# A change to a kernel

A Trainium2 kernel in Tile for eight cores. Each change is traced through the code before it is run; then its result is given, and at the end why.

## The inputs

From the reference program:

~~~python
kernel_name = 'mk_macaron_d1_jaxref_r4_ecf8da'
~~~

The reference program's inputs, by name, type and shape, before any split over the cores:

~~~text
L0_attn_x: bfloat16 [2, 1024, 512]
L0_attn_w_q: bfloat16 [512, 512]
L0_attn_w_k: bfloat16 [512, 512]
L0_attn_w_v: bfloat16 [512, 512]
L0_attn_w_o: bfloat16 [512, 512]
L0_ffn_weight: bfloat16 [512, 512]
L0_ffn_bias: bfloat16 [512]
L0_ffn_ln_gamma: bfloat16 [512]
L0_ffn_ln_beta: bfloat16 [512]
~~~

## The kernel

This version passes the check below.

~~~python
import numpy as np
import ml_dtypes
import concourse.bass as bass
import concourse.tile as tile
from concourse import mybir
from concourse.libnrt import ArmIdentity
from concourse.kernels.custom_comms.operand import get_peer_info
BF = mybir.dt.bfloat16
F32 = mybir.dt.float32
I16 = mybir.dt.int16
I32 = mybir.dt.int32
AF = mybir.ActivationFunctionType
AL = mybir.AluOpType
AX = mybir.AxisListType
ET = mybir.EngineType
SHIFT = 35.0
L_LO = 1e-25
L_HI = 1e33
SCALE = float(1.0 / np.sqrt(32.0))
def input_shard_spec():
    heads = (("core_b", "hbm"), None)
    return {
        "L0_attn_x": ("core_a", None, None),
        "L0_attn_w_q": heads,
        "L0_attn_w_k": heads,
        "L0_attn_w_v": heads,
    }
def _constants():
    ident = np.eye(128, dtype=np.float32)
    rot = np.zeros((128, 128), np.float32)
    for p in range(128):
        if p % 32 < 16:
            rot[p + 16, p] = -1.0
        else:
            rot[p - 16, p] = 1.0
    t = np.arange(1024, dtype=np.float32)
    inv = (1.0 / 10000.0 ** (np.arange(0, 32, 2, dtype=np.float32) / np.float32(32))).astype(np.float32)
    fr = np.outer(t, inv)
    emb = np.concatenate([fr, fr], -1)
    cos = np.tile(np.cos(emb).T, (4, 1))
    sin = np.tile(np.sin(emb).T, (4, 1))
    bf = ml_dtypes.bfloat16
    return (
        np.concatenate([ident, rot], 1).astype(bf),
        np.concatenate([cos, sin], 1).astype(np.float32),
    )
_BY = {}
for _k in range(128):
    _a = ArmIdentity(_k, n=128)
    _BY[_a.logical] = _a
def _peer(arm, r):
    dst = _BY[arm.logical - arm.logical % 8 + r].pa
    return get_peer_info(arm.pa, dst)
def kernel(tc, ins, outs):
    nc = tc.nc
    ident_np, trig_np = _constants()
    cst_d = nc.inline_tensor(ident_np, name="cst_tab")
    trig_d = nc.inline_tensor(trig_np, name="trig_tab")
    x_d = ins["L0_attn_x"][0]
    out_d = outs[0]
    with (
        tc.sbuf_pool(name="cpool", bufs=1) as cp,
        tc.sbuf_pool(name="wpool", bufs=1) as wp,
        tc.sbuf_pool(name="stat", bufs=4) as sp,
        tc.sbuf_pool(name="work", bufs=3) as wk,
        tc.sbuf_pool(name="probs", bufs=4) as pb,
        tc.psum_pool(name="psum", bufs=2) as pp,
    ):
        gat = [cp.tile([128, 4, 4, 128], BF, name=f"gat{t}") for t in range(2)]
        PW = [128, 64, 64]
        crecv = [cp.tile([128, 4, PW[p]], BF, name=f"crecv{p}") for p in range(3)]
        yrecv = [cp.tile([PW[p], 8, 512], BF, name=f"yrecv{p}") for p in range(3)]
        frecv = cp.tile([1, 8, 16], F32, name="frecv")
        crecv_x = cp.tile([128, 4, 256], BF, name="crecv_x")
        yrecv_x = cp.tile([128, 8, 2, 512], BF, name="yrecv_x")
        pid = nc.sync.partition_id()
        with tc.collective(
            replica_groups=[list(range(8))],
            shared_outs=[b[:] for b in (*gat, *crecv, *yrecv, frecv, crecv_x, yrecv_x)],
            sems=15,
        ) as cc:
            g_sem, c_sem, y_sem = cc.sems[0:2], cc.sems[2:5], (cc.sems[5:7], cc.sems[7:9], cc.sems[9:11])
            f_sem, cx_sem, yx_sem = cc.sems[11], cc.sems[12], cc.sems[13:15]
            def group_send(jobs, with_flag=False):
                total, ftotal = set(), set()
                for arm in tc.SwitchCoreId([ET.Pool], n=128):
                    me = arm.logical % 8
                    g = me // 4 * 4
                    for dst_of, src_of, sem, _ in jobs:
                        inc = 0
                        for d in (1, 2, 3, 0):
                            r = g + (me % 4 + d) % 4
                            info = _peer(arm, r)
                            cc.remote_dma(
                                dst_of(me % 4), src_of(r % 4), remote_sem=sem,
                                pid=info.peer_pid, routing_id=info.peer_routing_id,
                                dma_engine_mask=info.peer_dma_mask,
                            )
                            inc += bin(info.peer_dma_mask).count("1")
                        total.add(inc)
                    if with_flag:
                        finc = 0
                        for r in range(8):
                            info = _peer(arm, r)
                            cc.remote_dma(
                                frecv[:, me, :], flag[:], remote_sem=f_sem, pid=info.peer_pid,
                                routing_id=info.peer_routing_id, dma_engine_mask=info.peer_dma_mask,
                            )
                            finc += bin(_peer(_BY[arm.logical - me + r], me).peer_dma_mask).count("1")
                        ftotal.add(finc)
                assert len(total) == 1, total
                inc = total.pop()
                for k, (_, _, sem, bufs) in enumerate(jobs):
                    cc.wait_inc(sem, inc, acquire=bufs, expected_ns=2200)
                if with_flag:
                    assert len(ftotal) == 1, ftotal
                    cc.wait_inc(f_sem, ftotal.pop(), acquire=[frecv[:]], expected_ns=2200)
            region = tc.manual_schedule(engines={ET.PE, ET.Activation, ET.DVE})
            region.__enter__()
            wf = wp.tile([128, 4, 512], BF, name="wf")
            wv_ = ins["L0_ffn_weight"].rearrange("(o p) f -> p o f", p=128)
            cst = cp.tile([128, 256], BF, name="cst")
            nc.scalar.dma_start(out=wf[:, 0:2, :], in_=wv_[:, 0:2, :])
            nc.scalar.dma_start(out=wf[:, 2:4, :], in_=wv_[:, 2:4, :])
            nc.scalar.dma_start(out=cst[:], in_=cst_d[:, :])
            nc.scalar.preload_act_table_set("natural_log_exp_and_others")
            xs = cp.tile([128, 2, 512], BF, name="xs")
            j = pid % 4
            nc.sync.dma_start(out=xs[:, 0, :], in_=x_d[bass.ds(j * 128, 128), :])
            nc.sync.dma_start(out=xs[0:64, 1, :], in_=x_d[bass.ds(j * 64 + 512, 64), :])
            nc.sync.dma_start(out=xs[64:128, 1, :], in_=x_d[bass.ds(j * 64 + 768, 64), :])
            gb = cp.tile([8, 128], BF, name="gb")
            nc.sync.dma_start(out=gb[0:4, :], in_=ins["L0_ffn_ln_gamma"].rearrange("(a p) -> a p", p=128))
            nc.sync.dma_start(out=gb[4:8, :], in_=ins["L0_ffn_ln_beta"].rearrange("(a p) -> a p", p=128))
            brow0 = cp.tile([1, 512], BF, name="brow0")
            nc.sync.dma_start(out=brow0[:], in_=ins["L0_ffn_bias"].rearrange("(a p) -> a p", a=1))
            wqkv = wp.tile([128, 3, 512], BF, name="wqkv")
            for i, n in enumerate(("L0_attn_w_k", "L0_attn_w_q", "L0_attn_w_v")):
                nc.sync.dma_start(out=wqkv[:, i, :], in_=ins[n][:, :])
            trig = cp.tile([128, 2, 1024], F32, name="trig")
            tv = trig_d[:, :].rearrange("p (a t) -> p a t", a=2)
            for c in range(2):
                nc.sync.dma_start(out=trig[:, :, 512 * c : 512 * c + 512], in_=tv[:, :, 512 * c : 512 * c + 512])
            wo = wp.tile([128, 4, 512], BF, name="wo")
            nc.sync.dma_start(out=wo[:], in_=ins["L0_attn_w_o"].rearrange("(o p) f -> p o f", p=128))
            ident = cst[:, 0:128]
            rot = cst[:, 128:256]
            ones_f = cp.tile([128, 128], F32, name="ones_f")
            nc.vector.memset(ones_f[:], 1.0)
            ones_b = cp.tile([128, 128], BF, name="ones_b")
            nc.vector.memset(ones_b[:], 1.0)
            warm = cp.tile([128, 512], BF, name="warm_rhs")
            nc.vector.memset(warm[:], 0.0)
            eps2 = cp.tile([128, 1], F32, name="eps2")
            nc.vector.memset(eps2[:], 1e-10)
            eps1 = cp.tile([128, 1], F32, name="eps1")
            nc.vector.memset(eps1[:], 1e-5)
            nshift = cp.tile([128, 1], F32, name="nshift")
            nc.vector.memset(nshift[:], -SHIFT)
            mrow = cp.tile([128, 2, 128], BF, name="mrow")
            nc.gpsimd.memset(mrow[:], 0.0)
            nc.gpsimd.memset(mrow[:, 0, 64:128], 1.0)
            nc.gpsimd.memset(mrow[:, 1, 0:64], -1.0e30)
            vaug = cp.tile([128, 8, 4, 33], BF, name="vaug")
            nc.gpsimd.memset(vaug[:, :, :, 32:33], 1.0)
            def ln_stats(src, scale, eps):
                n = src.shape[0]
                st = sp.tile([n, 6], F32, name="st", tag=f"st{n}")
                mv = sp.tile([n, 2], F32, name="mv", tag=f"mv{n}")
                nc.vector.bn_stats(st[:], src)
                nc.vector.bn_aggr(mv[:], st[:])
                return rstd(mv, scale, eps)
            def rstd(mv, scale, eps):
                n = mv.shape[0]
                lnv = sp.tile([n, 1], F32, name="lnv", tag=f"lnv{n}")
                rs = sp.tile([n, 1], F32, name="rs", tag=f"rs{n}")
                nc.scalar.activation(lnv[:], mv[:, 1:2], AF.Ln, bias=eps[0:n], scale=scale)
                nc.scalar.activation(rs[:], lnv[:], AF.Exp, scale=-0.5)
                return mv, rs
            def dummy(n, where=None):
                if where is None:
                    where = pp.tile([128, 512], F32, name="warm", tag="big")[:]
                for _ in range(n):
                    nc.tensor.matmul(where, ones_b[:], warm[:], start=True, stop=True)
            def normed(src, mv, rs, tag):
                n = src.shape[0]
                xn = wk.tile([n, 512], BF, name="xn", tag=f"{tag}{n}", bufs=2)
                nc.vector.tensor_scalar(
                    out=xn[:], in0=src, scalar1=mv[:, 0:1], scalar2=rs[:], op0=AL.subtract, op1=AL.mult
                )
                return xn
            def transposed(xn, tag="m"):
                n = xn.shape[0]
                ps = pp.tile([128, 4, n], BF, name="t_ps", tag=tag)
                for ft in range(4):
                    nc.tensor.transpose(ps[:, ft, :], xn[:, ft * 128 : ft * 128 + 128], ident[0:n, 0:n])
                return ps
            asum = cp.tile([128, 3], F32, name="asum")
            junk = [wk.tile([128, 1024], BF, name=f"junk{i}", tag=f"junk{i}", bufs=1) for i in range(2)]
            wt_ps = []
            def w_transposes(os_):
                for o in os_:
                    for ft in range(4):
                        nc.tensor.transpose(
                            wt_ps[ft // 2][:, ft % 2, o * 128 : o * 128 + 128],
                            wf[:, o, ft * 128 : ft * 128 + 128], ident,
                        )
            def xt_evac(xt_ps):
                xt = wk.tile([128, 4, 128], BF, name="xt", tag="xt", bufs=2)
                for ft in range(4):
                    nc.scalar.activation(
                        xt[:, ft, :], xt_ps[:, ft, :], AF.Identity, scale=gcol[:, ft : ft + 1],
                        bias=gcol[:, 4 + ft : 5 + ft],
                    )
                return xt
            def ffn1(t, xt):
                for ft in range(4):
                    nc.tensor.matmul(ys[t][:], xt[:, ft, :], wt[:, ft, :], start=False, stop=(ft == 3))
            wti = wp.tile([128, 4, 512], I16, name="wti")
            wt = wp.tile([128, 4, 512], BF, name="wt")
            wtg = wp.tile([128, 4, 512], BF, name="wtg")
            wT = wp.tile([128, 3, 4, 128], BF, name="wT")
            wR = wp.tile([128, 2, 4, 128], BF, name="wR")
            x1 = cp.tile([128, 2, 512], BF, name="x1")
            xn2t = [cp.tile([128, 4, 128], BF, name=f"xn2t{t}") for t in range(2)]
            g_job = [
                (lambda s, t=t: gat[t][:, s], lambda r, t=t: xn2t[t][:], g_sem[t], [gat[t][:]]) for t in range(2)
            ]
            def rotated(i):
                src = wT[:, i].rearrange("p f (h a k) -> p (f h) a k", a=2, k=16)
                dst = wR[:, i].rearrange("p f (h a k) -> p (f h) a k", a=2, k=16)
                nc.vector.tensor_scalar(
                    out=dst[:, :, 0, :], in0=src[:, :, 1, :], scalar1=-1.0, scalar2=None, op0=AL.mult
                )
                nc.vector.tensor_copy(dst[:, :, 1, :], src[:, :, 0, :])
            ys = [pp.tile([128, 512], F32, name="y", tag="o") for _ in range(2)]
            spare = ys[1][:]
            dummy(7, spare)
            wt_ps += [pp.tile([128, 2, 512], BF, name="wt_ps", tag="big") for _ in range(2)]
            nc.scalar.activation(
                junk[0][:], wf[:, 0:2, :].rearrange("p a f -> p (a f)"), AF.Abs, accum_out=asum[:, 0:1]
            )
            nc.scalar.activation(junk[1][:, 0:512], wf[:, 2, :], AF.Abs, accum_out=asum[:, 1:2])
            nc.vector.tensor_reduce(
                out=asum[:, 2:3], in_=wf[:, 3, :], axis=AX.X, op=AL.add, apply_absolute_value=True
            )
            w_transposes((0, 1))
            mv0, rs0 = ln_stats(xs[:, 0, :], 1.0 + 1e-5, eps2)
            tot = pp.tile([128, 4], F32, name="tot", tag="m")
            nc.tensor.matmul(tot[:, 0:3], ones_f[:], asum[:], start=True, stop=True)
            w_transposes((2, 3))
            winv = cp.tile([128, 3], F32, name="winv")
            nc.vector.tensor_reduce(out=winv[:, 2:3], in_=tot[:, 0:3], axis=AX.X, op=AL.add)
            nc.vector.tensor_scalar(
                out=winv[:, 0:1], in0=winv[:, 2:3], scalar1=float(1.0 / (512 * 512)), scalar2=1e-5,
                op0=AL.mult, op1=AL.add,
            )
            nc.vector.reciprocal(winv[:, 1:2], winv[:, 0:1])
            gb_ps = pp.tile([128, 8], BF, name="gb_ps", tag="m")
            nc.tensor.transpose(gb_ps[:], gb[:], cst[0:8, 0:8])
            nc.tensor.matmul(ys[0][:], ident, xs[:, 0, :], start=True, stop=False)
            for ft in range(2, 4):
                nc.scalar.activation(wti[:, ft, :], wt_ps[1][:, ft % 2, :], AF.Copy, scale=winv[:, 1:2])
            xn = normed(xs[:, 0, :], mv0, rs0, "xn")
            for ft in range(2):
                nc.vector.tensor_scalar(
                    out=wti[:, ft, :], in0=wt_ps[0][:, ft, :], scalar1=winv[:, 1:2], scalar2=None, op0=AL.mult,
                )
            brow = cp.tile([1, 512], BF, name="brow")
            nc.vector.tensor_scalar(out=brow[:], in0=brow0[:], scalar1=0.5, scalar2=None, op0=AL.mult)
            gcol = cp.tile([128, 8], F32, name="gcol")
            nc.vector.tensor_scalar(out=gcol[:], in0=gb_ps[:], scalar1=0.5, scalar2=None, op0=AL.mult)
            dummy(1, spare)
            xt_ps = transposed(xn)
            dummy(4, spare)
            nc.tensor.matmul(ys[0][:], ones_b[0:1, :], brow[:], start=False, stop=False)
            for ft in range(4):
                nc.vector.tensor_scalar(
                    out=wt[:, ft, :], in0=wti[:, ft, :], scalar1=-1.0, scalar2=1.0, op0=AL.max, op1=AL.min
                )
            xt = xt_evac(xt_ps)
            w_ps = [transposed(wqkv[:, i, :], "big") for i in range(2)]
            dummy(1, spare)
            for ft in range(4):
                nc.tensor.matmul(ys[0][:], xt[:, ft, :], wt[:, ft, :], start=False, stop=(ft == 3))
            mv1, rs1 = ln_stats(xs[:, 1, :], 1.0 + 1e-5, eps2)
            nc.scalar.copy(wT[:, 0], w_ps[0][:])
            mv2, rs2 = ln_stats(ys[0][:], 1.0, eps1)
            xn = normed(xs[:, 1, :], mv1, rs1, "xn")
            dummy(5, spare)
            xt_ps = transposed(xn)
            xt = xt_evac(xt_ps)
            rotated(0)
            xn2 = normed(ys[0][:], mv2, rs2, "xn2")
            dummy(2, spare)
            xt2_ps = transposed(xn2)
            nc.vector.tensor_copy(xn2t[0][:], xt2_ps[:])
            group_send(g_job[0:1])
            nc.scalar.copy(wT[:, 1], w_ps[1][:])
            nc.tensor.matmul(ys[1][:], ident, xs[:, 1, :], start=True, stop=False)
            nc.tensor.matmul(ys[1][:], ones_b[0:1, :], brow[:], start=False, stop=False)
            ffn1(1, xt)
            w_psv = transposed(wqkv[:, 2, :], "m")
            nc.scalar.copy(wT[:, 2], w_psv[:])
            rotated(1)
            mv3, rs3 = ln_stats(ys[1][:], 1.0, eps1)
            nc.scalar.copy(x1[:, 0, :], ys[0][:])
            xn2 = normed(ys[1][:], mv3, rs3, "xn2")
            brow2 = cp.tile([33, 512], BF, name="brow2")
            nc.gpsimd.memset(brow2[:], 0.0)
            woT = wp.tile([128, 4, 512], BF, name="woT")
            def prep_wo(half):
                w_ps = pp.tile([128, 2, 512], BF, name="wo_ps", tag="m")
                for o in range(4):
                    for f in range(2):
                        ft = 2 * half + f
                        nc.tensor.transpose(
                            w_ps[:, f, o * 128 : o * 128 + 128], wo[:, o, ft * 128 : ft * 128 + 128], ident
                        )
                nc.scalar.copy(woT[:, 2 * half : 2 * half + 2, :], w_ps[:])
            prep_wo(0)
            def send_tile1():
                xt2_ps = transposed(xn2)
                nc.scalar.copy(xn2t[1][:], xt2_ps[:])
                group_send(g_job[1:2])
                prep_wo(1)
                nc.scalar.copy(x1[:, 1, :], ys[1][:])
            def prep_weight():
                for ft in range(4):
                    nc.vector.tensor_scalar(
                        out=wtg[:, ft, :], in0=wt[:, ft, :], scalar1=gcol[:, ft : ft + 1], scalar2=None, op0=AL.mult
                    )
            def prep_bias():
                bcol = cp.tile([128, 4], BF, name="bcol")
                nc.vector.tensor_copy(bcol[:], gcol[:, 4:8])
                b_ps = pp.tile([1, 512], F32, name="b_ps", tag="m")
                nc.tensor.matmul(b_ps[:], ones_b[0:1, 0:1], brow[:], start=True, stop=False)
                for ft in range(4):
                    nc.tensor.matmul(b_ps[:], bcol[:, ft : ft + 1], wt[:, ft, :], start=False, stop=(ft == 3))
                nc.vector.tensor_copy(brow2[0:1, :], b_ps[:])
                nc.vector.tensor_tensor(out=brow2[32:33, :], in0=b_ps[:], in1=brow2[0:1, :], op=AL.subtract)
            qk = [cp.tile([128, 1024], BF, name="kT"), cp.tile([128, 1024], BF, name="qT")]
            kT, qT = qk
            pend = {}
            def proj(which, g):
                ps = pp.tile([128, 2, 256], F32, name="pj", tag="m" if g else "big")
                for a, w in enumerate((wT,) if g else (wT, wR)):
                    for ft in range(4):
                        if g < 2:
                            tok = gat[0][:, 2 * g : 2 * g + 2, ft, :]
                        else:
                            tok = gat[1][:, :, ft, 64 * (g - 2) : 64 * (g - 2) + 64]
                        nc.tensor.matmul(ps[:, a, :], w[:, which, ft, :], tok, start=(ft == 0), stop=(ft == 3))
                if g:
                    sb = wk.tile([128, 256], BF, name="pj_sb", tag="pj_sb")
                    if g == 1:
                        nc.scalar.copy(sb[:], ps[:, 0, :])
                    else:
                        nc.vector.tensor_copy(sb[:], ps[:, 0, :])
                    pend[which, g] = (ps, sb)
                else:
                    pend[which, g] = (ps, None)
            def rope(which, g):
                ps, sb = pend.pop((which, g))
                cs = slice(256 * g, 256 * g + 256)
                if sb is not None:
                    nc.tensor.matmul(ps[:, 1, :], rot, sb[:], start=True, stop=True)
                tmp = wk.tile([128, 2, 256], F32, name="tmp", tag="tmp")
                nc.vector.tensor_tensor(out=tmp[:], in0=ps[:, 0:2, :], in1=trig[:, :, cs], op=AL.mult)
                eng = nc.gpsimd if which == 0 else nc.vector
                eng.tensor_tensor(out=qk[which][:, cs], in0=tmp[:, 0, :], in1=tmp[:, 1, :], op=AL.add)
            def vproj(g):
                ps = pp.tile([128, 2, 128], F32, name="vps", tag="o" if g < 2 else "m")
                for k in range(2):
                    for ft in range(4):
                        if g < 2:
                            nc.tensor.matmul(
                                ps[:, k, :], gat[0][:, 2 * g + k, ft, :], wT[:, 2, ft, :],
                                start=(ft == 0), stop=(ft == 3),
                            )
                            continue
                        for b in range(2):
                            nc.tensor.matmul(
                                ps[64 * b : 64 * b + 64, k, :],
                                gat[1][:, 2 * k + b, ft, 64 * (g - 2) : 64 * (g - 2) + 64],
                                wT[:, 2, ft, :], start=(ft == 0), stop=(ft == 3),
                            )
                out = vaug[:, 2 * g : 2 * g + 2, :, 0:32]
                src = ps[:].rearrange("p k (h d) -> p k h d", h=4)
                nc.vector.tensor_copy(out, src)
            PIECES = [[(0, 1), (2, 3)], [(4, 5)], [(6, 7)]]
            ctxT = [cp.tile([128, 256 * len(g)], BF, name=f"ctxT{p}") for p, g in enumerate(PIECES)]
            CHUNKS = {
                (0, 1): [[0, 1]], (2, 3): [[0, 1], [2, 3]], (4, 5): [[0, 1], [2, 3], [4, 5]],
                (6, 7): [[0, 1], [2, 3], [4, 5], [6, 7]],
            }
            UNITS = [(grp, kts, pair) for grp in CHUNKS for kts in CHUNKS[grp] for pair in range(2)]
            o_tiles = {}
            probs = {}
            def scores(i):
                grp, kts, pair = UNITS[i]
                s_ps = pp.tile([128, 2, 512], F32, name="s_ps", tag="big")
                segs = []
                col = 0
                for kt in kts:
                    qs = [q for q in grp if q >= kt]
                    n = 128 * len(qs)
                    for hh in range(2):
                        h = 2 * pair + hh
                        hp = slice(32 * h, 32 * h + 32)
                        kc = kT[hp, kt * 128 : kt * 128 + 128]
                        c0, q0 = col, qs[0] * 128
                        if kt in grp:
                            nc.tensor.matmul(
                                s_ps[:, hh, col : col + 128], mrow[hp.start : hp.start + 1, 0, :],
                                mrow[hp.start : hp.start + 1, 1, :], start=True, stop=False,
                            )
                            nc.tensor.matmul(
                                s_ps[:, hh, col : col + 128], kc, qT[hp, q0 : q0 + 128], start=False, stop=True
                            )
                            c0, q0 = c0 + 128, q0 + 128
                        if c0 < col + n:
                            nc.tensor.matmul(
                                s_ps[:, hh, c0 : col + n], kc, qT[hp, q0 : (qs[-1] + 1) * 128], start=True, stop=True
                            )
                    for q in qs:
                        segs.append((kt, q, col))
                        col += 128
                pt = pb.tile([128, 2, 512], BF, name="pt", tag="pt")
                nc.scalar.activation(pt[:, :, 0:col], s_ps[:, :, 0:col], AF.Exp, bias=nshift[:], scale=SCALE)
                probs[i] = (pt, segs)
            def weigh(i):
                grp, kts, pair = UNITS[i]
                if grp not in o_tiles:
                    bank = pp.tile([128, 512], F32, name="o_ps", tag="o")
                    o_tiles[grp] = [bank[:, 0:264].rearrange("p (a h d) -> p a h d", a=2, h=4), 0, bank]
                o_ps = o_tiles[grp][0]
                total = 4 * sum(q + 1 for q in grp)
                pt, segs = probs.pop(i)
                for kt, q, c0 in segs:
                    for hh in range(2):
                        h = 2 * pair + hh
                        k = o_tiles[grp][1]
                        nc.tensor.matmul(
                            o_ps[:, grp.index(q), h, :], pt[:, hh, c0 : c0 + 128], vaug[:, kt, h, :],
                            start=(k == 0), stop=(k == total - 1),
                        )
                        o_tiles[grp][1] += 1
            def keep_warm(grp, n):
                for _ in range(n):
                    nc.tensor.matmul(
                        o_tiles[grp][2][:, 264:512], ones_b[:], warm[:, 0:248], start=False, stop=False
                    )
            def to_ctx(cq, dst, split=1):
                n = cq.shape[1]
                c_ps = pp.tile([128, n, 128], BF, name="c_ps", tag="m")
                for i in range(n):
                    nc.tensor.transpose(c_ps[:, i, :], cq[:, i, :], ident)
                if split == 2:
                    nc.vector.tensor_copy(dst, c_ps[:, 0, :].rearrange("p (a t) -> p a t", a=2))
                else:
                    nc.vector.tensor_copy(dst.rearrange("p (n t) -> p n t", n=n), c_ps[:])
            eq = cp.tile([128, 4, 8], BF, name="eq")
            flag = cp.tile([1, 16], F32, name="flag")
            def normalise(k):
                grp = (2 * k, 2 * k + 1)
                o_ps = o_tiles[grp][0]
                ls = o_ps[:, :, :, 32:33]
                lc = sp.tile([128, 2, 4, 1], F32, name="lc", tag="lc")
                nc.vector.tensor_scalar(out=lc[:], in0=ls, scalar1=L_HI, scalar2=L_LO, op0=AL.min, op1=AL.max)
                rl = sp.tile([128, 2, 4, 1], F32, name="rl", tag="rl")
                nc.vector.reciprocal(rl[:], lc[:])
                cq = wk.tile([128, 2, 4, 32], BF, name="cq", tag="cq")
                nc.vector.tensor_tensor(
                    out=cq[:], in0=o_ps[:, :, :, 0:32], in1=rl[:].to_broadcast([128, 2, 4, 32]), op=AL.mult
                )
                nc.vector.tensor_tensor(
                    out=eq[:, k].rearrange("p (a b c) -> p a b c", a=2, c=1), in0=lc[:], in1=ls, op=AL.is_equal
                )
                pend["n", k] = cq
            def context(k):
                cq = pend.pop(("n", k))
                p = max(k - 1, 0)
                to_ctx(
                    cq[:].rearrange("p a h d -> p a (h d)"),
                    ctxT[p][:, 256 * (k % 2) : 256 * (k % 2) + 256] if p == 0 else ctxT[p][:],
                )
            def exact():
                ctx_x = cp.tile([128, 4, 256], BF, name="ctx_x")
                for q in range(8):
                    cqs = wk.tile([128, 1, 128], BF, name="cqs", tag="cqs", bufs=2)
                    nk = 128 * (q + 1)
                    qc = slice(128 * q, 128 * q + 128)
                    for h in range(4):
                        hp = slice(32 * h, 32 * h + 32)
                        s2 = pp.tile([128, 1024], F32, name="s2", tag="big")
                        for k0 in range(0, nk, 512):
                            k1 = min(k0 + 512, nk)
                            nc.tensor.matmul(s2[:, k0:k1], qT[hp, qc], kT[hp, k0:k1], start=True, stop=True)
                        mx = sp.tile([128, 3], F32, name="mx", tag="mx", bufs=2)
                        nc.vector.memset(mx[:, 1:2], -3.0e38)
                        nc.vector.tensor_reduce(out=mx[:, 0:1], in_=s2[:, 0 : nk - 64], axis=AX.X, op=AL.max)
                        nc.vector.tensor_reduce(
                            out=mx[64:128, 1:2], in_=s2[64:128, nk - 64 : nk], axis=AX.X, op=AL.max
                        )
                        nc.vector.tensor_tensor(out=mx[:, 2:3], in0=mx[:, 0:1], in1=mx[:, 1:2], op=AL.max)
                        dg = wk.tile([128, 128], BF, name="dg", tag="dg", bufs=2)
                        nc.vector.tensor_scalar(
                            out=dg[:], in0=ident, scalar1=mx[:, 2:3], scalar2=-1.0, op0=AL.mult, op1=AL.mult
                        )
                        st = pp.tile([128, 1024], F32, name="sT", tag="big")
                        for kt in range(q + 1):
                            kc = slice(128 * kt, 128 * kt + 128)
                            if kt == q:
                                nc.tensor.matmul(st[:, kc], mrow[hp.start : hp.start + 1, 0, :], mrow[hp.start : hp.start + 1, 1, :], start=True, stop=False)
                            nc.tensor.matmul(st[:, kc], kT[hp, kc], qT[hp, qc], start=kt != q, stop=False)
                            nc.tensor.matmul(st[:, kc], ones_b[:], dg[:], start=False, stop=True)
                        pt = pb.tile([128, 1024], BF, name="ptx", tag="pt")
                        nc.scalar.activation(pt[:, 0:nk], st[:, 0:nk], AF.Exp, scale=SCALE)
                        o2 = pp.tile([128, 33], F32, name="o2", tag="m")
                        for kt in range(q + 1):
                            nc.tensor.matmul(
                                o2[:], pt[:, 128 * kt : 128 * kt + 128], vaug[:, kt, h, :],
                                start=(kt == 0), stop=(kt == q),
                            )
                        r2 = sp.tile([128, 1], F32, name="r2", tag="r2", bufs=2)
                        nc.vector.reciprocal(r2[:], o2[:, 32:33])
                        nc.vector.tensor_scalar(
                            out=cqs[:, 0, hp], in0=o2[:, 0:32], scalar1=r2[:], scalar2=None, op0=AL.mult
                        )
                    if q < 4:
                        to_ctx(cqs[:], ctx_x[:, q, 0:128])
                    else:
                        r, col = 2 * (q % 2), 128 + 64 * (q // 2 - 2)
                        to_ctx(cqs[:], ctx_x[:, r : r + 2, col : col + 64], split=2)
                return ctx_x
            def piece_job(p):
                w = PW[p]
                return (lambda s: crecv[p][:, s, :], lambda r: ctxT[p][:, r * w : r * w + w], c_sem[p], [crecv[p][:]])
            def project(cr, sel, t, part, o=None):
                n = cr.shape[2]
                if part == 0:
                    o = pp.tile([n, 512], F32, name="op", tag="m")
                    nc.tensor.matmul(o[:], sel, x1[:, t, :], start=True, stop=False)
                for s in ((0, 1), (2, 3))[part]:
                    nc.tensor.matmul(o[:], cr[:, s, :], woT[:, s, :], start=False, stop=(s == 3))
                return o
            def tail_norm(o):
                n = o.shape[0]
                x2 = wk.tile([n, 512], BF, name="x2", tag=f"x2{n}", bufs=2)
                mv, rs = ln_stats(o[:], 1.0 + 1e-5, eps2)
                nc.vector.tensor_copy(x2[:], o[:])
                return x2, normed(x2[:], mv, rs, "xn")
            def tail_in(state):
                x2, xn = state
                n = x2.shape[0]
                y = pp.tile([n, 512], F32, name="y2", tag="o")
                nc.tensor.matmul(y[:], ones_b[0:33, 0:n], brow2[:], start=True, stop=False)
                xt_ps = transposed(xn)
                xt = wk.tile([128, 4, n], BF, name="xt", tag=f"xt{n}", bufs=2)
                nc.vector.tensor_copy(xt[:], xt_ps[:])
                return x2, y, xt
            def tail_mm(state, fts):
                x2, y, xt = state
                for ft in fts:
                    nc.tensor.matmul(y[:], xt[:, ft, :], wtg[:, ft, :], start=False, stop=(ft == 3))
            def tail_out(state):
                x2, y, xt = state
                n = x2.shape[0]
                yo = wk.tile([n, 512], BF, name="yo", tag=f"yo{n}", bufs=2)
                nc.vector.tensor_tensor(out=yo[:], in0=y[:], in1=x2[:], op=AL.add)
                return yo
            def project_of(p, part, o=None):
                return project(crecv[p], ident if p == 0 else cst[:, 64 * (p - 1) : 64 * p], min(p, 1), part, o)
            def final(p, yo):
                w = PW[p]
                t0 = (0, 512, 768)[p]
                for arm in tc.SwitchCoreId([ET.Pool, ET.SP], n=128):
                    me = arm.logical % 8
                    info = _peer(arm, 0)
                    cc.remote_dma(
                        yrecv[p][:, me, :], yo[:], remote_sem=y_sem[p][me // 4], pid=info.peer_pid,
                        routing_id=info.peer_routing_id, dma_engine_mask=info.peer_dma_mask,
                    )
                    if me == 0:
                        for b in range(2):
                            inc = sum(
                                bin(_peer(_BY[arm.logical + 4 * b + r], 0).peer_dma_mask).count("1")
                                for r in range(4)
                            )
                            got = yrecv[p][:, 4 * b : 4 * b + 4, :]
                            cc.wait_inc(y_sem[p][b], inc, acquire=[got])
                            nc.sync.dma_start(
                                out=out_d[b, t0 : t0 + 4 * w, :].rearrange("(j p) f -> p j f", p=w), in_=got
                            )
            H = {}
            fill = {
                0: lambda: (proj(0, 2), proj(1, 2)),
                1: lambda: (rope(0, 2), rope(1, 2)),
                2: lambda: normalise(0),
                3: lambda: vproj(2),
                4: lambda: (context(0), proj(0, 3)),
                5: lambda: proj(1, 3),
                6: lambda: (normalise(1), rope(0, 3)),
                7: lambda: rope(1, 3),
                8: lambda: (context(1), group_send([piece_job(0)]), vproj(3)),
                9: lambda: (prep_weight(), prep_bias()),
                10: lambda: keep_warm((4, 5), 2),
                11: lambda: H.update(a=project_of(0, 0)),
                12: lambda: (normalise(2), project_of(0, 1, H["a"])),
                13: lambda: (context(2), group_send([piece_job(1)]), H.update(a=tail_norm(H["a"])), keep_warm((6, 7), 1)),
                14: lambda: keep_warm((6, 7), 2),
                15: lambda: H.update(a=tail_in(H["a"])),
                16: lambda: (H.update(b=project_of(1, 0)), tail_mm(H["a"], (0, 1))),
                17: lambda: (
                    tail_mm(H["a"], (2, 3)), H.update(ya=tail_out(H["a"])), final(0, H["ya"]),
                    project_of(1, 1, H["b"]),
                ),
                18: lambda: H.update(b=tail_norm(H["b"])),
            }
            proj(0, 0)
            send_tile1()
            proj(1, 0)
            rope(0, 0)
            rope(1, 0)
            proj(0, 1)
            proj(1, 1)
            scores(0)
            scores(1)
            vproj(0)
            rope(0, 1)
            rope(1, 1)
            vproj(1)
            for i in range(len(UNITS)):
                if i + 2 < len(UNITS):
                    scores(i + 2)
                weigh(i)
                fill.get(i, lambda: None)()
            normalise(3)
            H["b"] = tail_in(H["b"])
            context(3)
            cnt = pp.tile([1, 32], F32, name="cnt", tag="m")
            nc.tensor.matmul(cnt[:], ones_b[:, 0:1], eq[:].rearrange("p a b -> p (a b)"), start=True, stop=True)
            bad = sp.tile([1, 1], F32, name="bad")
            nc.vector.tensor_reduce(out=bad[:], in_=cnt[:], axis=AX.X, op=AL.add)
            nc.vector.tensor_scalar(
                out=flag[:], in0=bad[:].to_broadcast([1, 16]), scalar1=4095.5, scalar2=None, op0=AL.is_lt
            )
            group_send([piece_job(2)], with_flag=True)
            tail_mm(H["b"], range(4))
            final(1, tail_out(H["b"]))
            dummy(6)
            o = project_of(2, 0)
            project_of(2, 1, o)
            state = tail_norm(o)
            dummy(7)
            state = tail_in(state)
            tail_mm(state, range(4))
            yC = tail_out(state)
            anybad = sp.tile([1, 1], F32, name="anybad")
            nc.vector.tensor_reduce(
                out=anybad[:], in_=frecv[:].rearrange("p a b -> p (a b)"), axis=AX.X, op=AL.add
            )
            flag_i = sp.tile([1, 1], I32, name="flag_i")
            nc.vector.tensor_copy(flag_i[:], anybad[:])
            final(2, yC)
            v = nc.values_load(flag_i[:])
            with tc.If(v > 0):
                ctx_x = exact()
                group_send([(lambda s: crecv_x[:, s, :], lambda r: ctx_x[:, r, :], cx_sem, [crecv_x[:]])])
                y_x = cp.tile([128, 2, 512], BF, name="y_x")
                for t in range(2):
                    cr = crecv_x[:, :, 128 * t : 128 * t + 128]
                    o = project(cr, ident, t, 0)
                    project(cr, ident, t, 1, o)
                    st = tail_in(tail_norm(o))
                    tail_mm(st, range(4))
                    yt = tail_out(st)
                    nc.vector.tensor_copy(y_x[:, t, :], yt[:])
                for arm in tc.SwitchCoreId([ET.Pool, ET.SP], n=128):
                    me = arm.logical % 8
                    info = _peer(arm, 0)
                    cc.remote_dma(
                        yrecv_x[:, me], y_x[:], remote_sem=yx_sem[me // 4], pid=info.peer_pid,
                        routing_id=info.peer_routing_id, dma_engine_mask=info.peer_dma_mask,
                    )
                    if me == 0:
                        for b in range(2):
                            inc = sum(
                                bin(_peer(_BY[arm.logical + 4 * b + r], 0).peer_dma_mask).count("1")
                                for r in range(4)
                            )
                            got = yrecv_x[:, 4 * b : 4 * b + 4]
                            cc.wait_inc(yx_sem[b], inc, acquire=[got])
                            for t0, w, rows, t in ((0, 128, 0, 0), (512, 64, 0, 1), (768, 64, 64, 1)):
                                nc.sync.dma_start(
                                    out=out_d[b, t0 : t0 + 4 * w, :].rearrange("(j p) f -> p j f", p=w),
                                    in_=got[rows : rows + w, :, t, :],
                                )
            region.__exit__(None, None, None)
~~~

## The check

Each version is built for the chip and then run in the instruction-level simulator with its race detector on. The run must end, and the outputs must be finite and agree with the reference within bounds. A version can fail by a data race, a semaphore race, a deadlock, NaN or inf, wrong values, a read of memory that it has not written, or a refusal by the build. The simulator fills memory that was never written with NaN and refuses most reads of bytes that still belong to an earlier tile. Tile gives a tile its slot at its first write; tiles of one tag take their slots in the order in which the code first writes them, while other ready work may be reordered; a deadlock over slots is found when the kernel is built. The race detector takes semaphore waits and drains, with what follows from them, as order. Queue order serves between TensorE's matmuls and transposes, except in the row-tile case below; on another engine it does not order a compute instruction's write after an earlier compute instruction's read, whatever the distance. It also counts as data races, when nothing orders them, two engines on one PSUM bank and 32-partition quadrant, reads included; two matmuls from different row tiles of one tiling mode into one bank and quadrant; and two Pool instructions in which different Q7 cores both read or both write the same 16 partitions, the cores being counted from each operand's start partition. A wait on an engine's compute instruction covers its earlier compute instructions. Most reads of SBUF or PSUM bytes last written under another tensor's name are refused, padding included.

## Change 1, to the kernel above

~~~diff
--- before.py
+++ after.py
@@ -270,6 +270,8 @@
             nc.vector.tensor_scalar(out=brow[:], in0=brow0[:], scalar1=0.5, scalar2=None, op0=AL.mult)
             gcol = cp.tile([128, 8], F32, name="gcol")
             nc.vector.tensor_scalar(out=gcol[:], in0=gb_ps[:], scalar1=0.5, scalar2=None, op0=AL.mult)
+            bcol = cp.tile([128, 4], BF, name="bcol")
+            nc.gpsimd.tensor_copy(bcol[:], gcol[:, 4:8])
             dummy(1, spare)
             xt_ps = transposed(xn)
             dummy(4, spare)
@@ -286,9 +288,18 @@
             mv1, rs1 = ln_stats(xs[:, 1, :], 1.0 + 1e-5, eps2)
             nc.scalar.copy(wT[:, 0], w_ps[0][:])
             mv2, rs2 = ln_stats(ys[0][:], 1.0, eps1)
+            b_ps = pp.tile([1, 512], F32, name="b_ps", tag="m")
+            nc.tensor.matmul(b_ps[:], ones_b[0:1, 0:1], brow[:], start=True, stop=False)
+            for ft in range(4):
+                nc.tensor.matmul(b_ps[:], bcol[:, ft : ft + 1], wt[:, ft, :], start=False, stop=(ft == 3))
             xn = normed(xs[:, 1, :], mv1, rs1, "xn")
-            dummy(5, spare)
             xt_ps = transposed(xn)
+            brow_f = cp.tile([33, 512], F32, name="brow_f")
+            nc.scalar.copy(brow_f[0:1, :], b_ps[:])
+            brow2 = cp.tile([33, 512], BF, name="brow2")
+            nc.gpsimd.memset(brow2[:], 0.0)
+            nc.gpsimd.tensor_copy(brow2[0:1, :], brow_f[0:1, :])
+            nc.gpsimd.tensor_tensor(out=brow2[32:33, :], in0=brow_f[0:1, :], in1=brow2[0:1, :], op=AL.subtract)
             xt = xt_evac(xt_ps)
             rotated(0)
             xn2 = normed(ys[0][:], mv2, rs2, "xn2")
@@ -306,8 +317,6 @@
             mv3, rs3 = ln_stats(ys[1][:], 1.0, eps1)
             nc.scalar.copy(x1[:, 0, :], ys[0][:])
             xn2 = normed(ys[1][:], mv3, rs3, "xn2")
-            brow2 = cp.tile([33, 512], BF, name="brow2")
-            nc.gpsimd.memset(brow2[:], 0.0)
             woT = wp.tile([128, 4, 512], BF, name="woT")
             def prep_wo(half):
                 w_ps = pp.tile([128, 2, 512], BF, name="wo_ps", tag="m")
@@ -330,15 +339,6 @@
                     nc.vector.tensor_scalar(
                         out=wtg[:, ft, :], in0=wt[:, ft, :], scalar1=gcol[:, ft : ft + 1], scalar2=None, op0=AL.mult
                     )
-            def prep_bias():
-                bcol = cp.tile([128, 4], BF, name="bcol")
-                nc.vector.tensor_copy(bcol[:], gcol[:, 4:8])
-                b_ps = pp.tile([1, 512], F32, name="b_ps", tag="m")
-                nc.tensor.matmul(b_ps[:], ones_b[0:1, 0:1], brow[:], start=True, stop=False)
-                for ft in range(4):
-                    nc.tensor.matmul(b_ps[:], bcol[:, ft : ft + 1], wt[:, ft, :], start=False, stop=(ft == 3))
-                nc.vector.tensor_copy(brow2[0:1, :], b_ps[:])
-                nc.vector.tensor_tensor(out=brow2[32:33, :], in0=b_ps[:], in1=brow2[0:1, :], op=AL.subtract)
             qk = [cp.tile([128, 1024], BF, name="kT"), cp.tile([128, 1024], BF, name="qT")]
             kT, qT = qk
             pend = {}
@@ -369,9 +369,9 @@
                 nc.vector.tensor_tensor(out=tmp[:], in0=ps[:, 0:2, :], in1=trig[:, :, cs], op=AL.mult)
                 eng = nc.gpsimd if which == 0 else nc.vector
                 eng.tensor_tensor(out=qk[which][:, cs], in0=tmp[:, 0, :], in1=tmp[:, 1, :], op=AL.add)
-            def vproj(g):
-                ps = pp.tile([128, 2, 128], F32, name="vps", tag="o" if g < 2 else "m")
-                for k in range(2):
+            def vproj(g, n=2):
+                ps = pp.tile([128, 4, 128], F32, name="vps", tag="o" if g < 2 else "m")
+                for k in range(n):
                     for ft in range(4):
                         if g < 2:
                             nc.tensor.matmul(
@@ -385,9 +385,8 @@
                                 gat[1][:, 2 * k + b, ft, 64 * (g - 2) : 64 * (g - 2) + 64],
                                 wT[:, 2, ft, :], start=(ft == 0), stop=(ft == 3),
                             )
-                out = vaug[:, 2 * g : 2 * g + 2, :, 0:32]
-                src = ps[:].rearrange("p k (h d) -> p k h d", h=4)
-                nc.vector.tensor_copy(out, src)
+                eng = nc.scalar.copy if g < 2 else nc.vector.tensor_copy
+                eng(vaug[:, 2 * g : 2 * g + n, :, 0:32], ps[:, 0:n, :].rearrange("p k (h d) -> p k h d", h=4))
             PIECES = [[(0, 1), (2, 3)], [(4, 5)], [(6, 7)]]
             ctxT = [cp.tile([128, 256 * len(g)], BF, name=f"ctxT{p}") for p, g in enumerate(PIECES)]
             CHUNKS = {
@@ -429,11 +428,13 @@
                 pt = pb.tile([128, 2, 512], BF, name="pt", tag="pt")
                 nc.scalar.activation(pt[:, :, 0:col], s_ps[:, :, 0:col], AF.Exp, bias=nshift[:], scale=SCALE)
                 probs[i] = (pt, segs)
-            def weigh(i):
-                grp, kts, pair = UNITS[i]
+            def open_bank(grp):
                 if grp not in o_tiles:
                     bank = pp.tile([128, 512], F32, name="o_ps", tag="o")
                     o_tiles[grp] = [bank[:, 0:264].rearrange("p (a h d) -> p a h d", a=2, h=4), 0, bank]
+            def weigh(i):
+                grp, kts, pair = UNITS[i]
+                open_bank(grp)
                 o_ps = o_tiles[grp][0]
                 total = 4 * sum(q + 1 for q in grp)
                 pt, segs = probs.pop(i)
@@ -447,6 +448,7 @@
                         )
                         o_tiles[grp][1] += 1
             def keep_warm(grp, n):
+                open_bank(grp)
                 for _ in range(n):
                     nc.tensor.matmul(
                         o_tiles[grp][2][:, 264:512], ones_b[:], warm[:, 0:248], start=False, stop=False
@@ -597,14 +599,14 @@
             fill = {
                 0: lambda: (proj(0, 2), proj(1, 2)),
                 1: lambda: (rope(0, 2), rope(1, 2)),
-                2: lambda: normalise(0),
+                2: lambda: (normalise(0), keep_warm((2, 3), 1)),
                 3: lambda: vproj(2),
                 4: lambda: (context(0), proj(0, 3)),
                 5: lambda: proj(1, 3),
                 6: lambda: (normalise(1), rope(0, 3)),
                 7: lambda: rope(1, 3),
                 8: lambda: (context(1), group_send([piece_job(0)]), vproj(3)),
-                9: lambda: (prep_weight(), prep_bias()),
+                9: lambda: (prep_weight(), keep_warm((4, 5), 2)),
                 10: lambda: keep_warm((4, 5), 2),
                 11: lambda: H.update(a=project_of(0, 0)),
                 12: lambda: (normalise(2), project_of(0, 1, H["a"])),
@@ -625,12 +627,12 @@
             rope(1, 0)
             proj(0, 1)
             proj(1, 1)
+            rope(0, 1)
             scores(0)
+            rope(1, 1)
             scores(1)
-            vproj(0)
-            rope(0, 1)
-            rope(1, 1)
-            vproj(1)
+            vproj(0, 4)
+            keep_warm((0, 1), 6)
             for i in range(len(UNITS)):
                 if i + 2 < len(UNITS):
                     scores(i + 2)
~~~

### Trace

1. The diff, hunk by hunk.
 - `bcol` is now a `cp` tile written by `nc.gpsimd.tensor_copy(bcol[:], gcol[:, 4:8])`, right after `gcol`.
 - `b_ps` (tag "m", one bank) and its five matmuls move up before the second `normed`. `dummy(5, spare)` goes. `brow_f` [33, 512] F32 is new, and `brow2` is filled by a Pool memset, copy and subtract.
 - The old `brow2` memset and `prep_bias` go.
 - `vproj(g, n=2)` allocates [128, 4, 128] F32, loops `range(n)`, and evacuates on ScalarE for g < 2.
 - `open_bank` is split out of `weigh`, and `keep_warm` calls it.
 - `fill` 2 and 9 gain `keep_warm`, and 9 loses `prep_bias`.
 - Before the unit loop, `rope(0, 1)` and `rope(1, 1)` interleave with the scores. One `vproj(0, 4)` replaces two calls, and `keep_warm((0, 1), 6)` is added.

2. `bcol`: does Pool read something illegal? `gcol` is an SBUF tile written by VectorE from `gb_ps`, and all 128 partitions of columns 4:8 exist by then. Pool touches only SBUF here. The five `b_ps` matmuls read `brow`, `bcol` and `wt`, and all three are written earlier in the text. The operands are sound.

3. Tag "m" has two slots. First writes run `tot`, `gb_ps`, first `xt_ps`, `b_ps`, second `xt_ps`, `xt2_ps`. `b_ps` replaces `gb_ps`, whose reader is the `gcol` operation. The second `xt_ps` replaces the first, read by the first `xt_evac`. `xt2_ps` needs `b_ps` released by `nc.scalar.copy(brow_f[0:1, :], b_ps[:])`. On ScalarE that copy precedes the second `xt_evac`, and its producers on TensorE precede the second `transposed(xn)`. No cycle forms, since Pool's `bcol` copy waits only on `gcol`.

4. `brow2` on Pool: memset of rows 0..32, copy into row 0, then subtract with output `brow2[32:33, :]` and inputs at partition 0. Row 0 of `brow_f` is written by ScalarE first, and rows 1..32 are never read. The result is the same high and low bias split as before.

5. Which Q7 cores write partitions 32..47? The memset starts at 0, so core 2 writes partition 32. The subtract's output starts at 32, so by the check's counting core 0 writes it. The Trainium skill's GPSIMD page says consecutive Pool instructions are no barrier between cores. The subtract also reads `brow2[0:1, :]` written by the preceding copy, so a completion wait on that copy would cover the earlier memset and `bcol` copy too.

6. What follows the subtract on Pool? The next compute instruction is `rope(0, 0)`'s `eng.tensor_tensor(out=qk[which][:, cs], ...)` with `nc.gpsimd`. Its core 2 writes partitions 32..47, on other bytes. It waits on VectorE's `tmp`, a chain that starts from `gat` and not from the subtract; `brow2`'s first consumer is `tail_in` at trip 15. Between them lie two `SwitchCoreId` blocks on Pool. Whether these drain Pool is not printed, and whether disjoint bytes in the same 16 partitions suffice rests on the check's wording. This stays a possible data race.

7. `vproj(0, 4)`: the tile is 4 × 128 × 4 = 2048 bytes, one bank. `gat[0][:, k, ft, :]` for k = 0..3 is in range. Each k opens with `start=(ft == 0)`, which clears the bank's bits, but earlier k groups are already complete and their data stays. ScalarE writes `vaug[:, 0:4, :, 0:32]`, and Pool's ones fill column 32. For g = 2 and 3, n is 2, and only `ps[:, 0:2, :]` is written and read.

8. Order of scores: unit 0 is group (0, 1), kts [0, 1], needing kT and qT columns 0..255, written by `rope(0, 0)` and `rope(1, 0)`. Unit 2 needs qT columns 256..511, written by `rope(1, 1)`, and unit 4 needs kT columns 256..511, written by `rope(0, 1)`, both before the loop. The two "m" slots held by `proj(0, 1)` and `proj(1, 1)` are released by those ropes. Nothing fails.

9. Tag "o": first writes are `ys[1]`, `ys[0]`, `vps`, then the bank of group (0, 1). With two slots, `vps` follows `ys[0]` and the new bank follows `ys[1]`, or the reverse if releases differ. Either predecessor is a full-bank tile. Releases exist: `ys[1]` is last read by `nc.scalar.copy(x1[:, 1, :], ys[1][:])`, and `vps` is freed before group (2, 3) at trip 2. No deadlock.

10. What does the first access to that new bank do? `keep_warm((0, 1), 6)` calls `open_bank`, then issues `nc.tensor.matmul(o_tiles[grp][2][:, 264:512], ones_b[:], warm[:, 0:248], start=False, stop=False)`. No matmul of this tile has yet had `start=True`. In the passing code every `keep_warm` came after the group's first `weigh`: group (4, 5) opens at unit 6 and is warmed at 10, and group (6, 7) opens at 12 and is warmed at 13.

11. What are the written-bits of columns 264..511 then? The slot last held `ys` (or `vps`); the matmuls of `ys` wrote all 512 columns on 128 partitions and set those bits. The Trainium skill's PSUM page says that ScalarE and VectorE accesses do not clear them, and that a matmul without `first_mm` accumulates where the bit is set. So the first warming matmul adds zeros to the old tile's values, which requires reading bytes last written under another tile's name. The check refuses such a read.

12. Could the values save it? `warm` is zero and the old values are finite, and columns 264..511 are never read by `normalise`. `weigh(0)` with k = 0 then clears the bank's bits and overwrites its own columns. The arithmetic result would be right; the fault is the read itself, on every schedule that keeps TensorE's written order.

13. The other new warmings: trip 2 comes after `weigh(2)` opened group (2, 3) with `start=True`; trip 9 comes after unit 6 opened (4, 5). Bits of columns 264..511 were cleared there, so the first matmul overwrites. `normalise(0)` reads a different bank from the one trip 2 warms. These close.

14. Weighing: the accumulation into an unopened bank is met on every schedule, before unit 0 is weighed. The Pool write of partition 32 by core 0 could be reported earlier, but depends on what the switch blocks do. The forecast is a refused read of another tile's data at `keep_warm((0, 1), 6)`; a data race is second, and a pass remains if accumulation is not treated as a read.

Verdict before the run: it reads memory that it has not written, or goes out of bounds (chance of passing: 24 in 100).

### Result

The version read memory that it had not written, or went out of bounds.

~~~text
concourse.bass_interp.WorkerFailure: Worker process crashed during simulation: 1 (exit code 1), 2 (exit code 1), 3 (exit code 1), 4 (exit code 1), 5 (exit code 1), 6 (exit code 1), 7 (exit code 1), 8 (exit code 1)
Worker 1 raised RuntimeError: Attempt to read data for psum tensor o_ps_1509 (id: 24) accessed memory that's potentially conflicting with
- y_184 (line 236, id: 2)
(The other workers' errors are in this exception's `raised`, and on stderr.)
~~~

## Trying a fix

Steps 10 and 11 found it: `o_ps_1509` is the bank that `keep_warm((0, 1), 6)` opens, and `y_184` (line 236, id 2) is the `ys` tile whose bytes its `start=False` matmul reads. A warming before the first weighing has to open the bank itself; later ones must not.

~~~diff
--- before.py
+++ after.py
@@ -452,5 +452,6 @@
                 for _ in range(n):
                     nc.tensor.matmul(
-                        o_tiles[grp][2][:, 264:512], ones_b[:], warm[:, 0:248], start=False, stop=False
+                        o_tiles[grp][2][:, 264:512], ones_b[:], warm[:, 0:248],
+                        start=(o_tiles[grp][1] == 0), stop=(o_tiles[grp][1] == 0),
                     )
             def to_ctx(cq, dst, split=1):
~~~

The six warmings become closed groups that overwrite columns 264 to 511, and `weigh(0)` still clears the bank's bits for its own sums. At trips 2, 9, 10, 13 and 14 the counter is above zero, so those matmuls stay `start=False`. No space or slot order changes. The main risk is the Pool subtract at partition 32: step 6 left its order before `rope(0, 0)` open. A pass is somewhat likelier than that race. Chance of passing: 62 in 100.

The patched version passed the check.

The run confirms that the opening `start` removes the refused read, and that nothing else failed the check, the Pool subtract at partition 32 included; the patched version was not run on a chip. The patch cures the fault: the six early warmings now overwrite instead of accumulating. It gives up no part of the change. Every other printed `keep_warm` call follows a `weigh` of its group, so no further place needs mending.

## Why change 1 failed

The deciding rule is the Trainium skill's PSUM page (a matmul without `first_mm` adds where the written-bit is set) together with the check's refusal of another tile's bytes. Before the change, each `keep_warm` followed a `weigh` of the same group, whose k = 0 `start` had cleared the whole bank's bits. On a chip the stale sum would land in columns that `normalise` and `weigh` never read, and `weigh(0)` clears the bits, so by the code only the checker objects (not run).

The trace in hindsight. The forecast was right, and steps 10 and 11 decided it. Step 9 left open which tile the new bank follows; the message names a `y` tile, without saying which of the two, so step 11's "(or `vps`)" is excluded for the reported read. Step 6's doubt about Pool's core 0 on partition 32 is not borne out by the failure: `scores(0)`, ahead of the refused matmul, needs `rope(0, 0)`, and no race was reported. The patched version keeps those Pool lines and passed, so the check raised nothing there; this says nothing about the chip. Step 6 rested on what the switch blocks do, which is not printed.

To carry over. When a filler matmul with `start=False` is added or moved ahead of the first accumulation into a PSUM tile, check which matmul last set the written-bits of those columns in that slot, and whether this tile has had a `start` yet.
